# Small bf16 constants loaded as one packed fp32 array, staged in an SBUF work buffer and converted on the Vector engine

A Trainium2 kernel in raw Bass, reviewed for correctness before it was run.

## The reference

~~~python
import numpy as np
import jax
import jax.numpy as jnp
def _softmax(x, axis=-1):
    return jax.nn.softmax(x, axis=axis)
def _gelu(x):
    return jax.nn.gelu(x, approximate=True)
def _silu(x):
    return jax.nn.silu(x)
def _sigmoid(x):
    return jax.nn.sigmoid(x)
def _layernorm(x, axis=-1, eps=1e-05):
    m = jnp.mean(x, axis=axis, keepdims=True)
    v = jnp.var(x, axis=axis, keepdims=True)
    return (x - m) / jnp.sqrt(v + eps)
def _scatter_add(tgt, idx, src, axis=0):
    return tgt.at[idx].add(src)
def _segment_sum(src, seg, n):
    return jax.ops.segment_sum(src, seg, n)
kernel_name = 'mk_hybrid_d1_jaxref_r8_f56ea9'
def setup_inputs(seed: int=0):
    np.random.seed(seed)
    _w = jnp.asarray
    def _L0_attn_a_setup():
        import jax, jax.numpy as jnp
        import numpy as np
        D_MODEL = 512
        N_HEADS = 32
        HEAD_DIM = D_MODEL // N_HEADS
        CLIP_QKV = 8.0
        ALIBI_BIAS_MAX = 8.0
        LN_EPS = 1e-05
        def _alibi_slopes(n_heads: int, bias_max: float) -> jnp.ndarray:
            next_pow2 = 2 ** int(np.ceil(np.log2(n_heads)))
            m = np.arange(1, next_pow2 + 1, dtype=np.float32) * (bias_max / next_pow2)
            slopes = 1.0 / np.power(2.0, m)
            if next_pow2 != n_heads:
                slopes = np.concatenate([slopes[1::2], slopes[::2]])[:n_heads]
            return jnp.asarray(slopes)
        def _layer_norm(x, w, b):
            mu = jnp.mean(x, axis=-1, keepdims=True)
            var = jnp.mean(jnp.square(x - mu), axis=-1, keepdims=True)
            return (x - mu) * jax.lax.rsqrt(var + LN_EPS) * w + b
        key = jax.random.key(seed)
        ks = jax.random.split(key, 3)
        B, S = (1, 256)
        hidden_states = jax.random.normal(ks[0], (B, S, D_MODEL), dtype=jnp.float32)
        Wqkv = jax.random.normal(ks[1], (3 * D_MODEL, D_MODEL), dtype=jnp.float32) * 0.02
        Wout = jax.random.normal(ks[2], (D_MODEL, D_MODEL), dtype=jnp.float32) * 0.02
        return {'hidden_states': hidden_states, 'Wqkv': Wqkv, 'q_ln_w': jnp.ones((D_MODEL,), jnp.float32), 'q_ln_b': jnp.zeros((D_MODEL,), jnp.float32), 'k_ln_w': jnp.ones((D_MODEL,), jnp.float32), 'k_ln_b': jnp.zeros((D_MODEL,), jnp.float32), 'Wout': Wout}
    _L0_attn_a_in = _L0_attn_a_setup()
    def _L0_attn_b_setup():
        import jax, jax.numpy as jnp
        import numpy as np
        import math
        B, L, D, H = (32, 64, 512, 32)
        HD = D // H
        key = jax.random.key(seed)
        ks = jax.random.split(key, 9)
        s = 1.0 / math.sqrt(D)
        return {'x': jax.random.normal(ks[0], (B, L, D), jnp.float32), 'Wq': jax.random.normal(ks[1], (D, D), jnp.float32) * s, 'bq': jax.random.normal(ks[2], (D,), jnp.float32) * s, 'Wk': jax.random.normal(ks[3], (D, D), jnp.float32) * s, 'bk': jax.random.normal(ks[4], (D,), jnp.float32) * s, 'Wv': jax.random.normal(ks[5], (D, D), jnp.float32) * s, 'bv': jax.random.normal(ks[6], (D,), jnp.float32) * s, 'Wo': jax.random.normal(ks[7], (D, D), jnp.float32) * s, 'bo': jax.random.normal(ks[8], (D,), jnp.float32) * s}
    _L0_attn_b_in = _L0_attn_b_setup()
    def _L0_ffn_setup():
        import jax, jax.numpy as jnp
        import numpy as np
        BATCH, TOK, DIM, OUT = (4, 256, 512, 512)
        E, R, TOP_K = (8, 16, 2)
        SCALING = 16.0 / R
        key = jax.random.key(seed)
        ks = jax.random.split(key, 6)
        return {'x': jax.random.normal(ks[0], (BATCH, TOK, DIM), dtype=jnp.float32), 'W_base': jax.random.normal(ks[1], (OUT, DIM), dtype=jnp.float32) / np.sqrt(DIM), 'b_base': jax.random.normal(ks[2], (OUT,), dtype=jnp.float32) * 0.01, 'W_gate': jax.random.normal(ks[3], (E, DIM), dtype=jnp.float32) * 0.01, 'A': jax.random.normal(ks[4], (E, R, DIM), dtype=jnp.float32) / np.sqrt(DIM), 'B': jax.random.normal(ks[5], (OUT, OUT // OUT * R * 0 + R), dtype=jnp.float32)[None].repeat(E, 0) * 0.0 + jax.random.normal(ks[5], (E, OUT, R), dtype=jnp.float32) * 0.02}
    _L0_ffn_in = _L0_ffn_setup()
    _d = {'L0_attn_a_hidden_states': _L0_attn_a_in['hidden_states'], 'L0_attn_a_Wqkv': _L0_attn_a_in['Wqkv'], 'L0_attn_a_q_ln_w': _L0_attn_a_in['q_ln_w'], 'L0_attn_a_q_ln_b': _L0_attn_a_in['q_ln_b'], 'L0_attn_a_k_ln_w': _L0_attn_a_in['k_ln_w'], 'L0_attn_a_k_ln_b': _L0_attn_a_in['k_ln_b'], 'L0_attn_a_Wout': _L0_attn_a_in['Wout'], 'L0_attn_b_Wq': _L0_attn_b_in['Wq'], 'L0_attn_b_bq': _L0_attn_b_in['bq'], 'L0_attn_b_Wk': _L0_attn_b_in['Wk'], 'L0_attn_b_bk': _L0_attn_b_in['bk'], 'L0_attn_b_Wv': _L0_attn_b_in['Wv'], 'L0_attn_b_bv': _L0_attn_b_in['bv'], 'L0_attn_b_Wo': _L0_attn_b_in['Wo'], 'L0_attn_b_bo': _L0_attn_b_in['bo'], 'L0_ffn_W_base': _L0_ffn_in['W_base'], 'L0_ffn_b_base': _L0_ffn_in['b_base'], 'L0_ffn_W_gate': _L0_ffn_in['W_gate'], 'L0_ffn_A': _L0_ffn_in['A'], 'L0_ffn_B': _L0_ffn_in['B']}
    _x0 = _d['L0_attn_a_hidden_states']
    _d['L0_attn_a_hidden_states'] = jax.random.normal(jax.random.fold_in(jax.random.key(seed), 1), (4, 256, 512), dtype=_x0.dtype)
    del _x0
    return _d
def reference(L0_attn_a_hidden_states, L0_attn_a_Wqkv, L0_attn_a_q_ln_w, L0_attn_a_q_ln_b, L0_attn_a_k_ln_w, L0_attn_a_k_ln_b, L0_attn_a_Wout, L0_attn_b_Wq, L0_attn_b_bq, L0_attn_b_Wk, L0_attn_b_bk, L0_attn_b_Wv, L0_attn_b_bv, L0_attn_b_Wo, L0_attn_b_bo, L0_ffn_W_base, L0_ffn_b_base, L0_ffn_W_gate, L0_ffn_A, L0_ffn_B):
    def _L0_attn_a_ref(hidden_states, Wqkv, q_ln_w, q_ln_b, k_ln_w, k_ln_b, Wout):
        import jax, jax.numpy as jnp
        import numpy as np
        D_MODEL = 512
        N_HEADS = 32
        HEAD_DIM = D_MODEL // N_HEADS
        CLIP_QKV = 8.0
        ALIBI_BIAS_MAX = 8.0
        LN_EPS = 1e-05
        def _alibi_slopes(n_heads: int, bias_max: float) -> jnp.ndarray:
            next_pow2 = 2 ** int(np.ceil(np.log2(n_heads)))
            m = np.arange(1, next_pow2 + 1, dtype=np.float32) * (bias_max / next_pow2)
            slopes = 1.0 / np.power(2.0, m)
            if next_pow2 != n_heads:
                slopes = np.concatenate([slopes[1::2], slopes[::2]])[:n_heads]
            return jnp.asarray(slopes)
        def _layer_norm(x, w, b):
            mu = jnp.mean(x, axis=-1, keepdims=True)
            var = jnp.mean(jnp.square(x - mu), axis=-1, keepdims=True)
            return (x - mu) * jax.lax.rsqrt(var + LN_EPS) * w + b
        B, S, _ = hidden_states.shape
        qkv = jnp.einsum('bsd,ed->bse', hidden_states, Wqkv)
        qkv = jnp.clip(qkv, -CLIP_QKV, CLIP_QKV)
        q, k, v = jnp.split(qkv, [D_MODEL, 2 * D_MODEL], axis=-1)
        q = _layer_norm(q, q_ln_w, q_ln_b)
        k = _layer_norm(k, k_ln_w, k_ln_b)
        q = q.reshape(B, S, N_HEADS, HEAD_DIM)
        k = k.reshape(B, S, N_HEADS, HEAD_DIM)
        v = v.reshape(B, S, N_HEADS, HEAD_DIM)
        scale = HEAD_DIM ** (-0.5)
        scores = jnp.einsum('bqhd,bkhd->bhqk', q, k) * scale
        slopes = _alibi_slopes(N_HEADS, ALIBI_BIAS_MAX)
        pos = jnp.arange(S)
        rel = (pos[None, :] - pos[:, None]).astype(jnp.float32)
        scores = scores + slopes[None, :, None, None] * rel[None, None]
        causal = pos[None, :] <= pos[:, None]
        scores = jnp.where(causal[None, None], scores, jnp.float32(-1e+30))
        probs = jax.nn.softmax(scores, axis=-1)
        out = jnp.einsum('bhqk,bkhd->bqhd', probs, v).reshape(B, S, D_MODEL)
        return jnp.einsum('bsd,ed->bse', out, Wout)
    def _L0_attn_b_ref(x, Wq, bq, Wk, bk, Wv, bv, Wo, bo):
        import jax, jax.numpy as jnp
        import numpy as np
        import math
        B, L, D, H = (32, 64, 512, 32)
        HD = D // H
        b, l, d = x.shape
        h, hd = (H, HD)
        q = (x @ Wq.T + bq).reshape(b, l, h, hd).transpose(0, 2, 1, 3)
        k = (x @ Wk.T + bk).reshape(b, l, h, hd).transpose(0, 2, 1, 3)
        v = (x @ Wv.T + bv).reshape(b, l, h, hd).transpose(0, 2, 1, 3)
        scores = jnp.einsum('bhqd,bhkd->bhqk', q, k) / math.sqrt(hd)
        causal = jnp.tril(jnp.ones((l, l), bool))
        scores = jnp.where(causal, scores, -jnp.inf)
        att = jax.nn.softmax(scores, axis=-1)
        out = jnp.einsum('bhqk,bhkd->bhqd', att, v)
        out = out.transpose(0, 2, 1, 3).reshape(b, l, d)
        return out @ Wo.T + bo
    def _L0_ffn_ref(x, W_base, b_base, W_gate, A, B):
        import jax, jax.numpy as jnp
        import numpy as np
        BATCH, TOK, DIM, OUT = (4, 256, 512, 512)
        E, R, TOP_K = (8, 16, 2)
        SCALING = 16.0 / R
        result = jnp.einsum('bnd,od->bno', x, W_base) + b_base
        logits = jnp.einsum('bnd,ed->bne', x, W_gate)
        probs = jax.nn.softmax(logits.astype(jnp.float32), axis=-1)
        top_p, top_i = jax.lax.top_k(probs, TOP_K)
        top_p = top_p / jnp.sum(top_p, axis=-1, keepdims=True)
        top_p = top_p.astype(x.dtype)
        route_w = jnp.sum(jax.nn.one_hot(top_i, E, dtype=x.dtype) * top_p[..., None], axis=-2)
        h = jnp.einsum('bnd,erd->bner', x, A)
        hw = h * route_w[..., None]
        delta = jnp.einsum('bner,eor->bno', hw, B)
        return result + delta * SCALING
    x = L0_attn_a_hidden_states
    x = x + _L0_attn_a_ref(_layernorm(x, axis=-1), L0_attn_a_Wqkv, L0_attn_a_q_ln_w, L0_attn_a_q_ln_b, L0_attn_a_k_ln_w, L0_attn_a_k_ln_b, L0_attn_a_Wout)
    x = x + _L0_ffn_ref(_layernorm(x, axis=-1), L0_ffn_W_base, L0_ffn_b_base, L0_ffn_W_gate, L0_ffn_A, L0_ffn_B)
    x = x + _L0_attn_b_ref(_layernorm(x, axis=-1), L0_attn_b_Wq, L0_attn_b_bq, L0_attn_b_Wk, L0_attn_b_bk, L0_attn_b_Wv, L0_attn_b_bv, L0_attn_b_Wo, L0_attn_b_bo)
    x = x + _L0_ffn_ref(_layernorm(x, axis=-1), L0_ffn_W_base, L0_ffn_b_base, L0_ffn_W_gate, L0_ffn_A, L0_ffn_B)
    return x
_drawn_inputs = setup_inputs
def setup_inputs(seed=0):
    import zlib
    import numpy as np
    out = dict(_drawn_inputs(seed))
    spreads = {'L0_attn_a_q_ln_w': (1.0, 0.6),
     'L0_attn_a_q_ln_b': (0.0, 0.8),
     'L0_attn_a_k_ln_w': (1.0, 0.6),
     'L0_attn_a_k_ln_b': (0.0, 0.8)}
    factors = {'L0_attn_b_bq': 8.0, 'L0_attn_b_bk': 8.0, 'L0_ffn_b_base': 5.855}
    for name, (base, spread) in spreads.items():
        noise = np.random.default_rng([zlib.crc32(name.encode()), seed]).standard_normal(out[name].shape)
        drawn = base * np.exp(spread * noise) if base else spread * noise
        out[name] = jnp.asarray(drawn.astype(out[name].dtype))
    for name, factor in factors.items():
        out[name] = (out[name] * factor).astype(out[name].dtype)
    return out
~~~

## The kernel before

This version passed the check below.

Parts that the change does not touch are left out, as marked.

~~~python
from contextlib import ExitStack
import concourse.bass as bass
from concourse import mybir
F32 = mybir.dt.float32
F32R = mybir.dt.float32r
BF16 = mybir.dt.bfloat16
ALU = mybir.AluOpType
ACT = mybir.ActivationFunctionType
AX_X = mybir.AxisListType.X
P = 128
D = 512
KC = D // P
H = 32
HD = D // H
SEQ = 256
NT = SEQ // P
NB = 4
NP = H // 2
NG = NP // 4
E = 8
R = 16
STAGES = 2 * NB
HROWS = 64
EXTRA = 3 * HD
LAG = 6
PT_RING = 3
LN_EPS = 1e-5
CLIP = 8.0
def iteration_plan(g):
# ... lines 30 to 63 left out
    put(6, has_last, "h", last, 0)
    put(6, has_last, "h", last, 1)
    put(7, has_last, "route", last)
    put(8, has_next, "xt", nxt, 1)
    put(9, has_next, "expand", nxt, 0)
    put(10, has_last, "hwt", last)
    put(11, has_last, "ffn", last, 0)
    put(13, has_last, "ffn", last, 1)
    put(14, has_last, "ffn_out", last, 0)
    put(15, has_next, "qkv", nxt, 1, 0)
    put(16, has_last, "ffn_out", last, 1)
    put(17, has_next, "qkv_out", nxt, 1, 0)
    put(17, has_next, "qkv", nxt, 1, 1)
    put(19, has_next, "qkv_out", nxt, 1, 1)
    put(19, has_next, "qkv", nxt, 1, 2)
    put(21, has_next, "qkv_out", nxt, 1, 2)
    for s in range(NP + LAG + 3):
        if g < STAGES:
            add(s < NP, "s", g, s)
            if s % 4 == 0 and 4 <= s <= NP:
                add(True, "m", g, s // 4 - 1)
            p = s - LAG
            add(0 <= p < NP, "st", g, p)
        steps += fill.get(s, [])
        if g < STAGES:
            add(p >= 2 and p % 2 == 0 and p // 2 - 1 < NP // 2, "pv", g, p // 2 - 1)
            add(p >= 3 and p % 2 == 1 and (p - 3) // 2 < NP // 2 and (p - 3) // 2 >= 0, "o", g, (p - 3) // 2)
            if s == NP + LAG + 2:
                add(True, "o", g, NP // 2 - 1)
    return steps
def whole_plan():
    steps = [("ln1", 0), ("xt", 0, 0)]
    steps += [("qkv", 0, 0, n) for n in range(3)] + [("qkv_out", 0, 0, n) for n in range(3)]
    steps += [("expand", 0, 0), ("xt", 0, 1)]
    steps += [("qkv", 0, 1, n) for n in range(3)] + [("qkv_out", 0, 1, n) for n in range(3)]
    for g in range(STAGES + 1):
        steps += iteration_plan(g)
    return list(dict.fromkeys(steps))
def build(nc, x_in, consts, wqkv, wout, wbase, wgate, wlow, rows, mid, out):
    c_ident, c_bf, c_kaug, c_qaug, c_kblock, c_tri, c_fence = consts
    plan = whole_plan()
    mm_units = [s for s in plan if s[0] in ("wo", "h", "ffn", "qkv")]
    tr_units = [s for s in plan if s[0] in ("xt", "at", "x2t", "hwt", "m", "o")]
    mm_no = {s: n for n, s in enumerate(mm_units)}
    tr_no = {s: n for n, s in enumerate(tr_units)}
    with ExitStack() as ctx:
        def sb(name, shape, dt=F32):
            return ctx.enter_context(nc.sbuf_tensor(name, shape, dt))
        def sem(name):
            return ctx.enter_context(nc.semaphore(name))
        wq_h = sb("wq_h", [P, 3, KC, D], F32R)
        wq_l = sb("wq_l", [P, 3, KC, D], F32R)
        wo_h = sb("wo_h", [P, KC, D], F32R)
        wo_l = sb("wo_l", [P, KC, D], F32R)
        wb_h = sb("wb_h", [P, KC, D], F32R)
        wb_l = sb("wb_l", [P, KC, D], F32R)
        wg_h = sb("wg_h", [P, KC, E + E * R], F32R)
        wg_l = sb("wg_l", [P, KC, E + E * R], F32R)
        wl_h = sb("wl_h", [P, D], F32R)
        wl_l = sb("wl_l", [P, D], F32R)
        stage = sb("stage", [P, 2, D])
        row = sb("row", [P, 5, D])
        qt = sb("qt", [P, NP, SEQ], F32R)
        kt = sb("kt", [P, NP, SEQ], F32R)
        qa = sb("qa", [P, H, HROWS], F32R)
        ka = sb("ka", [P, H, HROWS], F32R)
        qf = sb("qf", [P, 2, D])
        vn = sb("vn", [P, NT, D])
        v = sb("v", [P, NT, H, HD + 1])
        pt = sb("pt", [P, PT_RING, 2, SEQ + P])
        xa = sb("xa", [P, NT, D])
        x2 = sb("x2", [P, NT, D])
        xt_h = sb("xt_h", [P, NT, KC, P], F32R)
        xt_l = sb("xt_l", [P, NT, KC, P], F32R)
        at_h = sb("at_h", [P, NT, KC, P], F32R)
        at_l = sb("at_l", [P, NT, KC, P], F32R)
        on = sb("on", [P, NT, D])
        ot = sb("ot", [P, SEQ])
        hs = sb("hs", [P, NT, E + E * R])
        hw_h = sb("hw_h", [P, NT, P], F32R)
        hw_l = sb("hw_l", [P, NT, P], F32R)
        ident_r = sb("ident_r", [P, P], F32R)
        ident = ident_r[:, :].bitcast(F32)
        cbf = sb("cbf", [P, 2 * P], BF16)
        nmt_f = hs[:, 0, 0:P]
        kblock = sb("kblock", [P, H, 2])
        fence = sb("fence", [P, 2, NT, 8], BF16)
        tri = sb("tri", [P, E, E], BF16)
        neg_half = sb("neg_half", [P, 2])
        st1 = sb("st1", [P, NT, 6])
        mv1 = sb("mv1", [P, NT, 2])
        ve1 = sb("ve1", [P, NT])
        rs1 = sb("rs1", [P, NT])
        st2 = sb("st2", [P, NT, 6])
        mv2 = sb("mv2", [P, NT, 2])
        ve2 = sb("ve2", [P, NT])
        rs2 = sb("rs2", [P, NT])
        stq = sb("stq", [P, 2, 6])
        mvq = sb("mvq", [P, 2, 2])
        veq = sb("veq", [P, 2])
        rsq = sb("rsq", [P, 2])
        pm = sb("pm", [P, NP, 2, 3])
        nm = sb("nm", [P, 2, 4, NT])
        nms = sb("nms", [P, NG, 2, 2, 4 * NT], F32R)
        nmt = sb("nmt", [P, P], F32R)
        rc = sb("rc", [P, NT, 4])
        mxl = sb("mxl", [P, NT])
        zl = sb("zl", [P, NT, E])
        el = sb("el", [P, NT, E])
        esum = sb("esum", [P, NT])
        erec = sb("erec", [P, NT])
        pr = sb("pr", [P, NT, E])
        gt = sb("gt", [P, NT * E, E], BF16)
        ge = sb("ge", [P, NT * E, E], BF16)
        rank = sb("rank", [P, NT, E])
        ps_s = ctx.enter_context(nc.psum_tensor("ps_s", [P, 1024], F32))
        ps_st = ctx.enter_context(nc.psum_tensor("ps_st", [P, 1024], F32))
        ps_mm = ctx.enter_context(nc.psum_tensor("ps_mm", [P, 2, D], F32))
        ps_tr = ctx.enter_context(nc.psum_tensor("ps_tr", [P, D], F32))
        ps_pv = ctx.enter_context(nc.psum_tensor("ps_pv", [P, D], F32))
        names = """const_in ident_ready kaug_ready rt2_step half_ready ones_ready nms_zeroed pv_zeroed
            stage_a stage_b stage_c wsplit_h wsplit_l row_in
            xa_in x2_in x2_bias ln1_step ln1_rstd ln1_norm xt_done xth_ready xtl_ready
            qkv_done qkv_out lnq_step lnq_rstd lnq_norm q_scaled q_ready exp_hi exp_lo aug_set
            t_done t_dve t_act v_copied s_done s_max nm_step mt_done nmt_copied mrow_in
            st_done st_exp p_masked pv_done o_copied ot_done o_rec o_norm at_done ath_ready atl_ready
            wo_done wo_out ln2_step ln2_rstd ln2_norm x2t_done x2h_ready x2l_ready x2_plus
            h_done h_out rt_step rt_exp hw_ready hwt_done hwh_ready hwl_ready ffn_done y_ready y_stored""".split()
        S = {n: sem(n) for n in names}
        def v_tile(g, t):
            return NT * g + t + 1
        reads_done = {
            "xt": lambda g, t: (S["xtl_ready"], v_tile(g, t)),
            "at": lambda g, t: (S["atl_ready"], v_tile(g, t)),
            "x2t": lambda g, t: (S["x2l_ready"], v_tile(g, t)),
            "hwt": lambda g: (S["hwl_ready"], g + 1),
            "m": lambda g, n: (S["nmt_copied"], NG * g + n + 1),
            "o": lambda g, n: (S["o_norm"], NP // 2 * g + n + 1),
            "wo": lambda g, t: (S["wo_out"], v_tile(g, t)),
            "h": lambda g, t: (S["h_out"], v_tile(g, t)),
            "ffn": lambda g, t: (S["y_ready"], v_tile(g, t)),
            "qkv": lambda g, t, n: (S["qkv_out"], 3 * NT * g + 3 * t + n + 1),
        }
        def wait_tr_free(eng, step):
            if tr_no[step] >= 1:
                prev = tr_units[tr_no[step] - 1]
                eng.wait_ge(*reads_done[prev[0]](*prev[1:]))
        def wait_mm_free(eng, step):
            if mm_no[step] >= 2:
                prev = mm_units[mm_no[step] - 2]
                eng.wait_ge(*reads_done[prev[0]](*prev[1:]))
        def mm_bank(step):
            return ps_mm[:, mm_no[step] % 2, :]
        def chunks(kind):
            big = [(wqkv[kind, n, c], wq_h[:, n, c, :], wq_l[:, n, c, :]) for n in range(3) for c in range(KC)]
            small = [(wout[kind, c], wo_h[:, c, :], wo_l[:, c, :]) for c in range(KC)]
            return big, small
        big_a, out_a = chunks(0)
        big_b, out_b = chunks(1)
        ffn_w = [(wbase[c], wb_h[:, c, :], wb_l[:, c, :]) for c in range(KC)]
        ffn_w += [(wgate[c], wg_h[:, c, :], wg_l[:, c, :]) for c in range(KC)]
        ffn_w += [(wlow, wl_h[:, :], wl_l[:, :])]
        pieces = big_a + out_a + ffn_w + big_b + out_b
        N_QKV_A = len(big_a)
        N_OUT_A = N_QKV_A + len(out_a)
        N_FFN = N_OUT_A + len(ffn_w)
        N_QKV_B = N_FFN + len(big_b)
        N_OUT_B = N_QKV_B + len(out_b)
        N_EARLY = N_QKV_A
        ring = [stage[:, 0, :], stage[:, 1, :], *(pt[:, i, :, :].rearrange("p e q -> p (e q)")[:, 0:D] for i in range(PT_RING))]
        sem_in = [sem(f"piece_in{i}") for i in range(len(ring))]
        slot_of, count_of, uses, prev_of = [], [], [0] * len(ring), []
        last_use = {}
        for n in range(len(pieces)):
            i = n % len(ring) if n < N_EARLY else n % 2
            slot_of.append(i)
            uses[i] += 1
            count_of.append(16 * uses[i])
            prev_of.append(last_use.get(i))
            last_use[i] = n
        def width(n):
            return pieces[n][0].shape[-1]
        block = ctx.enter_context(nc.Block())
        @block.sync
        def _(sp):
            def load_piece(n):
                if prev_of[n] is not None:
                    sp.wait_ge(S["wsplit_l"], prev_of[n] + 1)
                if n == N_FFN:
                    sp.wait_ge(S["qkv_done"], 3 * NT * NB)
                sp.dma_start(ring[slot_of[n]][:, 0:width(n)], pieces[n][0]).then_inc(sem_in[slot_of[n]], 16)
            def source(g):
                src = x_in if g < NB else mid
                b = g % NB
                return src[b * SEQ:(b + 1) * SEQ, :].rearrange("(t p) d -> p t d", p=P)
            sp.dma_start(xa[:, :, :], source(0)).then_inc(S["xa_in"], 16)
            load_piece(0)
            load_piece(1)
            sp.dma_start(nmt_f[:, :], c_ident).then_inc(S["const_in"], 16)
            sp.dma_start(cbf[:, :], c_bf).then_inc(S["const_in"], 16)
            sp.dma_start(kblock[:, :, :], c_kblock).then_inc(S["const_in"], 16)
            sp.dma_start(tri[:, :, :], c_tri).then_inc(S["const_in"], 16)
            sp.dma_start(fence[:, :, :, :], c_fence).then_inc(S["const_in"], 16)
            sp.dma_start(x2[:, 0, :], c_kaug).then_inc(S["const_in"], 16)
            sp.dma_start(x2[:, 1, :], c_qaug).then_inc(S["const_in"], 16)
            for n in range(2, 5):
                load_piece(n)
            for n in range(4):
                sp.dma_start(row[:, n, :], rows[n:n + 1, :].partition_broadcast(P)).then_inc(S["row_in"], 16)
            sp.dma_start(row[:, 4, :], rows[8:9, :].partition_broadcast(P)).then_inc(S["row_in"], 16)
            for n in range(5, N_FFN):
                load_piece(n)
            sp.wait_ge(S["kaug_ready"], 2)
            sp.dma_start(x2[:, :, :], source(0)).then_inc(S["x2_in"], 16)
            for step in plan:
                kind, g = step[0], step[1]
                if kind == "xt" and step[2] == 1 and g + 1 < STAGES:
                    sp.wait_ge(S["xt_done"], v_tile(g, 1))
                    if g + 1 >= NB:
                        sp.wait_ge(S["y_stored"], 16 * (g + 1 - NB + 1))
                    sp.dma_start(xa[:, :, :], source(g + 1)).then_inc(S["xa_in"], 16)
                if kind == "m":
                    n = step[2]
                    sp.wait_ge(S["nmt_copied"], NG * g + n + 1)
                    for e in range(2):
                        r0 = 32 * n + 16 * e
                        sp.dma_start(qt[HROWS * e + EXTRA:HROWS * e + EXTRA + 2, 4 * n:4 * n + 4, :]
                                     .bitcast(F32),
                                     nmt[r0:r0 + 16, :].bitcast(F32)).then_inc(S["mrow_in"], 16)
                if kind == "ffn_out" and step[2] == 1:
                    sp.wait_ge(S["y_ready"], v_tile(g, 1))
                    dst = mid if g < NB else out
                    b = g % NB
                    sp.dma_start(dst[b * SEQ:(b + 1) * SEQ, :].rearrange("(t p) d -> p t d", p=P),
                                 x2[:, :, :]).then_inc(S["y_stored"], 16)
                    if g + 1 < STAGES:
                        sp.wait_ge(S["y_stored"], 16 * (g + 1))
                        sp.dma_start(x2[:, :, :], source(g + 1)).then_inc(S["x2_in"], 16)
                if kind == "qkv_out" and g == NB - 1 and step[2:] == (1, 2):
                    sp.wait_ge(S["q_ready"], 2 * NT * NB)
                    for n in range(4):
                        sp.dma_start(row[:, n, :], rows[4 + n:5 + n, :].partition_broadcast(P))\
                          .then_inc(S["row_in"], 16)
                    for n in range(N_FFN, N_QKV_B):
                        load_piece(n)
                if kind == "wo_out" and g == NB - 1 and step[2] == 1:
                    for n in range(N_QKV_B, N_OUT_B):
                        load_piece(n)
            sp.wait_ge(S["y_stored"], 16 * STAGES)
        @block.tensor
        def _(pe):
            def split_product(dst, a_h, a_l, b_h, b_l, n_chunks, start=True, stop=True):
                todo = [(a, b, c) for c in range(n_chunks) for a, b in ((a_h, b_h), (a_h, b_l), (a_l, b_h))]
                for i, (a, b, c) in enumerate(todo):
                    ins = pe.matmul(dst, a(c), b(c), start=start and i == 0, stop=stop and i == len(todo) - 1)
                return ins
            def turn(src, parts, done):
                for c in range(parts):
                    ins = pe.transpose(ps_tr[:, c * P:(c + 1) * P], src(c), ident)
                ins.then_inc(done, 1)
            def xt(g, t):
# ... lines 325 to 353 left out
            def s_step(g, p):
# ... lines 355 to 359 left out
                for e in range(2):
                    bank = ps_s[:, e * D:(e + 1) * D]
                    pe.matmul(bank[:, 0:2 * P], cbf[:, 0:P],
                              cbf[:, P:2 * P].rearrange("p (r k) -> p r k", r=1).broadcast_to([P, 2, P]),
                              start=True, stop=False, skip_group_check=True)
                for e in range(2):
# ... lines 366 to 392 left out
            def pv_step(g, n):
# ... lines 394 to 396 left out
                k = NP // 2 * g + n
                pe.wait_ge(S["o_copied"], k) if k else pe.wait_ge(S["pv_zeroed"], 1)
                for part in range(NT):
                    for j in range(4):
# ... lines 401 to 405 left out
                        else:
                            rhs, cols = pair[:, P:2 * P], slice(P, SEQ)
                        ins = pe.matmul(ps_pv[32 * j:32 * j + HD + 1, cols], v[:, part, h, :], rhs,
                                        start=part == 0, stop=part == 1, skip_group_check=True,
                                        tile_position=(0, 32 * j))
                ins.then_inc(S["pv_done"], 1)
            def o_step(g, n):
                k = NP // 2 * g + n
                pe.wait_ge(S["o_copied"], k + 1)
                wait_tr_free(pe, ("o", g, n))
                for t in range(NT):
                    ins = pe.transpose(ps_tr[:, t * P:(t + 1) * P], ot[:, t * P:(t + 1) * P], ident)
                ins.then_inc(S["ot_done"], 1)
            def at(g, t):
                pe.wait_ge(S["o_norm"], NP // 2 * (g + 1))
                wait_tr_free(pe, ("at", g, t))
                turn(lambda c: on[:, t, c * P:(c + 1) * P], KC, S["at_done"])
            def wo(g, t):
                pe.wait_ge(S["atl_ready"], v_tile(g, t))
                wait_mm_free(pe, ("wo", g, t))
                pe.wait_ge(S["wsplit_l"], N_OUT_A if g < NB else N_OUT_B)
                split_product(mm_bank(("wo", g, t)), lambda c: at_h[:, t, c, :], lambda c: at_l[:, t, c, :],
                              lambda c: wo_h[:, c, :], lambda c: wo_l[:, c, :], KC).then_inc(S["wo_done"], 1)
            def x2t(g, t):
                pe.wait_ge(S["ln2_norm"], v_tile(g, t))
                wait_tr_free(pe, ("x2t", g, t))
                turn(lambda c: on[:, t, c * P:(c + 1) * P], KC, S["x2t_done"])
            def h_step(g, t):
                pe.wait_ge(S["x2l_ready"], v_tile(g, t))
                wait_mm_free(pe, ("h", g, t))
                pe.wait_ge(S["wsplit_l"], N_FFN)
                split_product(mm_bank(("h", g, t))[:, 0:E + E * R], lambda c: at_h[:, t, c, :],
                              lambda c: at_l[:, t, c, :], lambda c: wg_h[:, c, :], lambda c: wg_l[:, c, :], KC)\
                    .then_inc(S["h_done"], 1)
            def hwt(g):
                pe.wait_ge(S["hw_ready"], g + 1)
                wait_tr_free(pe, ("hwt", g))
                turn(lambda t: hs[:, t, E:E + E * R], NT, S["hwt_done"])
            def ffn(g, t):
                wait_mm_free(pe, ("ffn", g, t))
                dst = mm_bank(("ffn", g, t))
                split_product(dst, lambda c: at_h[:, t, c, :], lambda c: at_l[:, t, c, :],
                              lambda c: wb_h[:, c, :], lambda c: wb_l[:, c, :], KC, stop=False)
                pe.wait_ge(S["hwl_ready"], g + 1)
                split_product(dst, lambda c: hw_h[:, t, :], lambda c: hw_l[:, t, :],
                              lambda c: wl_h[:, :], lambda c: wl_l[:, :], 1, start=False)\
                    .then_inc(S["ffn_done"], 1)
            pe.wait_ge(S["const_in"], 16 * 7)
            pe.wait_ge(S["ident_ready"], 1)
            does = {"xt": xt, "qkv": qkv, "t": t_step, "s": s_step, "m": m_step, "st": st_step, "pv": pv_step,
                    "o": o_step, "at": at, "wo": wo, "x2t": x2t, "h": h_step, "hwt": hwt, "ffn": ffn}
            for step in plan:
                if step[0] in does:
                    does[step[0]](*step[1:])
        @block.scalar
        def _(act):
            def split_high(n):
                act.wait_ge(sem_in[slot_of[n]], count_of[n])
                if n == N_FFN:
                    act.wait_ge(S["qkv_done"], 3 * NT * NB)
                if n == N_QKV_B:
                    act.wait_ge(S["wo_done"], NT * NB)
                nc.scalar.activation(pieces[n][1], ring[slot_of[n]][:, 0:width(n)], ACT.Copy)\
                    .then_inc(S["wsplit_h"], 1)
            def high(dst, done, ready, n):
                act.wait_ge(done, n)
                nc.scalar.activation(dst, ps_tr[:, :].rearrange("p (c q) -> p c q", c=KC), ACT.Copy).then_inc(ready, 1)
            def xt(g, t):
                if g:
                    act.wait_ge(S["qkv_done"], 3 * NT * (g - 1) + 3 * t + 3)
                high(xt_h[:, t, :, :], S["xt_done"], S["xth_ready"], v_tile(g, t))
            def expand(g, t):
                for u, dst in enumerate((qa, ka)):
                    act.wait_ge(S["q_ready"], 2 * (NT * g + t) + u + 1)
                    k = NT * g + t
                    if k:
                        act.wait_ge(S["t_done"], 4 * k)
                    act.wait_ge(S["kaug_ready"], 2) if k == 0 else None
                    step = (2, 1)[u]
                    o = dst[:, :, 0:EXTRA + HD].rearrange("p h (r d) -> p h r d", d=HD)[:, :, 0:step + 1:step, :]
                    i = qf[:, u, :].rearrange("p (h r d) -> p h r d", h=H, r=1).broadcast_to([P, H, 2, HD])
                    nc.scalar.activation(o, i, ACT.Copy).then_inc(S["exp_hi"], 1)
            def t_step(g, t):
                for u, dst in enumerate((qt, kt)):
                    act.wait_ge(S["t_done"], 4 * (NT * g + t) + 2 * u + 2)
                    nc.scalar.activation(dst[:, 8:16, t * P:(t + 1) * P],
                                         ps_st[:, :].rearrange("p (i q) -> p i q", i=8), ACT.Copy)\
                        .then_inc(S["t_act"], 1)
            def v_copy(g):
                if g:
                    act.wait_ge(S["pv_done"], NP // 2 * g)
                else:
                    act.wait_ge(S["ones_ready"], 1)
                act.wait_ge(S["qkv_out"], 3 * NT * (g + 1))
                nc.scalar.activation(v[:, :, :, 0:HD], vn[:, :, :].rearrange("p t (h d) -> p t h d", d=HD), ACT.Copy)\
                    .then_inc(S["v_copied"], 1)
            def m_step(g, n):
# ... lines 503 to 507 left out
            def st_step(g, p):
# ... lines 509 to 515 left out
                nc.scalar.activation(pt[:, p % PT_RING, :, :],
                                     ps_st[:, :].rearrange("p (e q) -> p e q", e=2)[:, :, 0:SEQ + P], ACT.Exp, scale=HD ** -0.5)\
                    .then_inc(S["st_exp"], 1)
            def pv_step(g, n):
# ... lines 520 to 560 left out
        def _(pool):
# ... lines 562 to 566 left out
            def power(dst, src, n):
                return nc.gpsimd.tensor_tensor(dst, src, neg_half[:, 0:n], ALU.pow)
            def ln1(g):
                pool.wait_ge(S["ln1_step"], 3 * NT * (g + 1))
# ... lines 571 to 578 left out
            def qkv_out(g, t, n):
                if n < 2 and g < NB:
# ... lines 581 to 584 left out
                    pool.wait_ge(S["row_in"], 16 * 5) if k == 0 else None
                    nc.gpsimd.tensor_tensor(qf[:, n, :], qf[:, n, :], row[:, 2 * n, :], ALU.mult)\
                        .then_inc(S["q_scaled"], 1)
                    pool.wait_ge(S["q_scaled"], k + 1)
                    nc.gpsimd.tensor_tensor(qf[:, n, :], qf[:, n, :], row[:, 2 * n + 1, :], ALU.add)\
                        .then_inc(S["q_ready"], 1)
                if g == NB - 1 and (t, n) == (1, 2):
                    for k in range(N_FFN, N_QKV_B):
                        split_low(k)
            def expand(g, t):
                for u, dst in enumerate((qa, ka)):
                    k = 2 * (NT * g + t) + u
                    pool.wait_ge(S["exp_hi"], k + 1)
                    c = (HD, 2 * HD)[u]
                    nc.gpsimd.tensor_tensor(dst[:, :, c:c + HD],
                                            qf[:, u, :].rearrange("p (h d) -> p h d", d=HD),
                                            dst[:, :, 0:HD], ALU.subtract).then_inc(S["exp_lo"], 1)
                for dst, c in ((qa, 0), (ka, 1)):
                    nc.gpsimd.tensor_copy(dst[:, :, EXTRA + 8:HROWS],
                                          fence[:, c, t, :].rearrange("p (h r) -> p h r", h=1)
                                          .broadcast_to([P, H, 8]))
                if g < NB:
                    nc.gpsimd.memset(qa[:, :, EXTRA + 6:EXTRA + 8].bitcast(F32), float(t))
                    if t == 0:
                        nc.gpsimd.tensor_copy(ka[:, :, EXTRA + 6:EXTRA + 8], kblock[:, :, :])\
                            .then_inc(S["aug_set"], 1)
                    else:
# ... lines 612 to 627 left out
            def at(g, t):
                if g >= NB:
# ... lines 630 to 632 left out
                    nc.gpsimd.tensor_tensor(x2[:, t, :], x2[:, t, :], row[:, 3, :], ALU.add)\
                        .then_inc(S["x2_bias"], 1)
            nc.gpsimd.memset(neg_half[:, :], -0.5).then_inc(S["half_ready"], 1)
            pool.wait_ge(S["half_ready"], 1)
            for n in range(N_QKV_A):
                split_low(n)
# ... lines 639 to 649 left out
        def _(dve):
# ... lines 651 to 670 left out
            def qkv_out(g, t, n):
# ... lines 672 to 678 left out
                else:
                    dst = qf[:, n, :]
                    if k >= 2:
                        dve.wait_ge(S["exp_lo"], k - 1)
# ... lines 683 to 708 left out
            def m_step(g, n):
# ... lines 710 to 721 left out
                else:
                    dve.wait_ge(S["nms_zeroed"], 1)
                nc.vector.tensor_copy(nms[:, n, :, 0, :], flat).then_inc(S["nm_step"], 1)
                dve.wait_ge(S["nm_step"], k + 3)
                nc.vector.tensor_tensor(nms[:, n, :, 1, :], flat, nms[:, n, :, 0, :], ALU.subtract)\
                    .then_inc(S["nm_step"], 1)
            def o_step(g, n):
# ... lines 729 to 731 left out
                if k:
                    dve.wait_ge(S["o_norm"], k)
                nc.vector.reciprocal(rc[:, :, :], view[:, :, :, HD]).then_inc(S["o_rec"], 1)
                dve.wait_ge(S["o_rec"], k + 1)
                if g and n == 0:
                    dve.wait_ge(S["x2t_done"], NT * g)
                o = on[:, :, 4 * HD * n:4 * HD * (n + 1)].rearrange("p t (j d) -> p t j d", j=4)
                nc.vector.tensor_tensor(o, view[:, :, :, 0:HD],
                                        rc[:, :, :].rearrange("p t (j r) -> p t j r", r=1).broadcast_to([P, NT, 4, HD]),
                                        ALU.mult).then_inc(S["o_norm"], 1)
            def at(g, t):
# ... lines 743 to 766 left out
            def route(g):
                k = 8 * g
                st = S["rt_step"]
                def bc(ap):
                    return ap.rearrange("p (t r) -> p t r", r=1).broadcast_to([P, NT, E])
                dve.wait_ge(S["h_out"], NT * (g + 1))
                nc.vector.tensor_reduce(mxl[:, :], hs[:, :, 0:E], AX_X, ALU.max).then_inc(st, 1)
# ... lines 774 to 788 left out
                dve.wait_ge(st, k + 6)
                tri2 = tri[:, :, :]
                for t in range(NT):
                    ins = nc.vector.tensor_tensor(ge[:, t * E:(t + 1) * E, :], ge[:, t * E:(t + 1) * E, :], tri2,
                                                  ALU.mult)
                ins.then_inc(st, 1)
                dve.wait_ge(st, k + 7)
                nc.vector.tensor_tensor(gt[:, :, :], gt[:, :, :], ge[:, :, :], ALU.max).then_inc(st, 1)
                dve.wait_ge(st, k + 8)
                r2 = S["rt2_step"]
                k2 = 5 * g
                nc.vector.tensor_reduce(rank[:, :, :].rearrange("p t i -> p (t i)"), gt[:, :, :], AX_X, ALU.add)\
                    .then_inc(r2, 1)
                dve.wait_ge(r2, k2 + 1)
                nc.vector.scalar_tensor_tensor(pr[:, :, :].rearrange("p t i -> p (t i)"),
                                               rank[:, :, :].rearrange("p t i -> p (t i)"), 1.5,
                                               pr[:, :, :].rearrange("p t i -> p (t i)"), ALU.is_lt, ALU.mult)\
                    .then_inc(r2, 1)
                dve.wait_ge(r2, k2 + 2)
                nc.vector.tensor_reduce(esum[:, :], pr[:, :, :], AX_X, ALU.add).then_inc(r2, 1)
                dve.wait_ge(r2, k2 + 3)
                nc.vector.reciprocal(erec[:, :], esum[:, :]).then_inc(r2, 1)
                dve.wait_ge(r2, k2 + 4)
                nc.vector.tensor_tensor(pr[:, :, :], pr[:, :, :], bc(erec[:, :]), ALU.mult).then_inc(r2, 1)
                dve.wait_ge(r2, k2 + 5)
                for t in range(NT):
                    o = hs[:, t, E:E + E * R].rearrange("p (e r) -> p e r", e=E)
                    w = pr[:, t, :].rearrange("p (e r) -> p e r", r=1).broadcast_to([P, E, R])
                    ins = nc.vector.tensor_tensor(o, o, w, ALU.mult)
                ins.then_inc(S["hw_ready"], 1)
            def hwt(g):
                dve.wait_ge(S["hwh_ready"], g + 1)
                nc.vector.tensor_tensor(hw_l[:, :, :], ps_tr[:, 0:NT * P].rearrange("p (t q) -> p t q", t=NT),
                                        hw_h[:, :, :], ALU.subtract).then_inc(S["hwl_ready"], 1)
            def ffn_out(g, t):
                dve.wait_ge(S["ffn_done"], v_tile(g, t))
                dve.wait_ge(S["x2_plus"], v_tile(g, t))
                nc.vector.tensor_tensor(x2[:, t, :], mm_bank(("ffn", g, t)), x2[:, t, :], ALU.add)\
                    .then_inc(S["y_ready"], 1)
            nc.vector.memset(ps_pv[:, :], 0.0).then_inc(S["pv_zeroed"], 1)
            nc.vector.memset(v[:, :, :, HD:HD + 1], 1.0).then_inc(S["ones_ready"], 1)
            nc.vector.memset(nms[:, :, :, :, :].bitcast(F32), 0.0).then_inc(S["nms_zeroed"], 1)
            dve.wait_ge(S["const_in"], 16 * 7)
            nc.vector.tensor_copy(ident_r[:, :], nmt_f[:, :]).then_inc(S["ident_ready"], 1)
            nc.vector.tensor_copy(ka[:, :, EXTRA:HROWS], x2[:, 0, :].rearrange("p (h r) -> p h r", h=H))\
                .then_inc(S["kaug_ready"], 1)
            nc.vector.tensor_copy(qa[:, :, EXTRA:HROWS], x2[:, 1, :].rearrange("p (h r) -> p h r", h=H))\
                .then_inc(S["kaug_ready"], 1)
            does = {"ln1": ln1, "xt": xt, "qkv_out": qkv_out, "t": t_step, "s": s_step, "m": m_step, "o": o_step,
                    "at": at, "wo_out": wo_out, "ln2": ln2, "x2t": x2t, "h": h_step, "route": route, "hwt": hwt,
                    "ffn_out": ffn_out}
            for step in plan:
                if step[0] == "x2t":
                    x2t_norm(*step[1:])
                if step[0] in does:
                    does[step[0]](*step[1:])
def constants():
    import numpy as np
    import ml_dtypes
    def high(a):
        m, e = np.frexp(a.astype(np.float64))
        return np.ldexp(np.rint(m * 4096) / 4096, e).astype(np.float32)
    ident = np.eye(P, dtype=np.float32)
    q, k = np.arange(P)[:, None], np.arange(P)[None, :]
    mask = np.where(k > q, -1e30, 0.0).astype(np.float32)
    cbf = np.concatenate([ident, mask], 1).astype(ml_dtypes.bfloat16)
    m = np.arange(1, H + 1, dtype=np.float32) * np.float32(8.0 / H)
    slope = (1.0 / np.power(np.float32(2.0), m)).astype(np.float32)
    root = np.float32(HD ** 0.5)
    kaug = np.zeros((P, H, HD), np.float32)
    qaug = np.zeros((P, H, HD), np.float32)
    pos = np.arange(P, dtype=np.float32)[:, None]
    kaug[:, :, 0:2] = 1.0
    a = (slope[None, :] * pos).astype(np.float32) * root
    kaug[:, :, 2] = high(a)
    kaug[:, :, 3] = a - high(a)
    qaug[:, :, 2:4] = 1.0
    s4 = slope * root
    kaug[:, :, 4] = -high(s4)
    kaug[:, :, 5] = -(s4 - high(s4))
    qaug[:, :, 4:6] = pos[:, :, None]
    kblock = np.zeros((P, H, 2), np.float32)
    kblock[:, :, 0] = -high(s4) * P
    kblock[:, :, 1] = -(s4 - high(s4)) * P
    blk = (np.arange(NT)[None, :] * P + np.arange(P)[:, None]) // 32
    n8 = np.arange(8)
    fence = np.zeros((P, 2, NT, 8), np.float32)
    fence[:, 0] = blk[:, :, None] < n8
    fence[:, 1] = np.where(blk[:, :, None] == n8, -(2.0 ** 100), 0.0)
    tri = np.broadcast_to(np.tril(np.ones((E, E), np.float32), -1)[None], (P, E, E))
    return [ident, cbf, kaug.reshape(P, H * HD), qaug.reshape(P, H * HD), kblock, np.ascontiguousarray(tri).astype(ml_dtypes.bfloat16),
            fence.astype(ml_dtypes.bfloat16)]
def kernel(**inputs):
    import numpy as np
    import concourse.bacc as bacc
    from concourse.bass_utils import run_bass_kernel_spmd as run
    nc = bacc.Bacc("TRN2", target_bir_lowering=False, num_devices=1)
    i = {k: np.asarray(a) for k, a in inputs.items()}
    arrays = {}
    def given(name, a):
        a = np.ascontiguousarray(a)
        arrays[name] = a
        return nc.dram_tensor(name, a.shape, mybir.dt.from_np(a.dtype), kind="ExternalInput").ap()
    def turned(w):
        return w.T.reshape(KC, P, -1)
    x = given("x", i["L0_attn_a_hidden_states"].reshape(NB * SEQ, D))
    consts = [given(f"const{n}", a) for n, a in enumerate(constants())]
    a3 = i["L0_attn_a_Wqkv"].reshape(3, D, D)
    b3 = np.stack([i["L0_attn_b_Wq"], i["L0_attn_b_Wk"], i["L0_attn_b_Wv"]])
    wqkv = given("wqkv", np.stack([np.stack([turned(w) for w in ws]) for ws in (a3, b3)]))
    wout = given("wout", np.stack([turned(i["L0_attn_a_Wout"]), turned(i["L0_attn_b_Wo"])]))
    wbase = given("wbase", turned(i["L0_ffn_W_base"]))
    wgate = given("wgate", turned(np.concatenate([i["L0_ffn_W_gate"], i["L0_ffn_A"].reshape(E * R, D)])))
    wlow = given("wlow", i["L0_ffn_B"].transpose(0, 2, 1).reshape(E * R, D))
    rows = given("rows", np.stack([i["L0_attn_a_q_ln_w"], i["L0_attn_a_q_ln_b"], i["L0_attn_a_k_ln_w"],
                                   i["L0_attn_a_k_ln_b"], i["L0_attn_b_bq"], i["L0_attn_b_bk"],
                                   i["L0_attn_b_bv"], i["L0_attn_b_bo"], i["L0_ffn_b_base"]]))
    mid = nc.dram_tensor("mid", (NB * SEQ, D), F32, kind="Internal").ap()
    out = nc.dram_tensor("out", (NB * SEQ, D), F32, kind="ExternalOutput").ap()
    build(nc, x, consts, wqkv, wout, wbase, wgate, wlow, rows, mid, out)
    r = run(nc, [arrays], core_ids=[0])
    return r.results[0]["out"].reshape(NB, SEQ, D)
~~~

## The change

The identity, the triangular mask, the fence table and the rank tie-break table used to arrive as three separate bf16 inputs with three small DMAs. They are now packed into one fp32 array, loaded with a single DMA into the still idle `qf[:, 0, :]`, and cast into the resident bf16 tiles by three Vector-engine copies. The mask value becomes `-(2.0 ** 100)`, so every packed constant is exact in bf16. A new semaphore `small_ready` tells the Tensor engine when the converted tiles exist.

~~~diff
--- before.py
+++ after.py
@@ -99,9 +99,9 @@
     for g in range(STAGES + 1):
         steps += iteration_plan(g)
     return list(dict.fromkeys(steps))
 def build(nc, x_in, consts, wqkv, wout, wbase, wgate, wlow, rows, mid, out):
-    c_ident, c_bf, c_kaug, c_qaug, c_kblock, c_tri, c_fence = consts
+    c_ident, c_small, c_kaug, c_qaug, c_kblock = consts
     plan = whole_plan()
     mm_units = [s for s in plan if s[0] in ("wo", "h", "ffn", "qkv")]
     tr_units = [s for s in plan if s[0] in ("xt", "at", "x2t", "hwt", "m", "o")]
     mm_no = {s: n for n, s in enumerate(mm_units)}
@@ -180,9 +180,9 @@
         ps_st = ctx.enter_context(nc.psum_tensor("ps_st", [P, 1024], F32))
         ps_mm = ctx.enter_context(nc.psum_tensor("ps_mm", [P, 2, D], F32))
         ps_tr = ctx.enter_context(nc.psum_tensor("ps_tr", [P, D], F32))
         ps_pv = ctx.enter_context(nc.psum_tensor("ps_pv", [P, D], F32))
-        names = """const_in ident_ready kaug_ready rt2_step half_ready ones_ready nms_zeroed pv_zeroed
+        names = """const_in small_ready ident_ready kaug_ready rt2_step half_ready ones_ready nms_zeroed pv_zeroed
             stage_a stage_b stage_c wsplit_h wsplit_l row_in
             xa_in x2_in x2_bias ln1_step ln1_rstd ln1_norm xt_done xth_ready xtl_ready
             qkv_done qkv_out lnq_step lnq_rstd lnq_norm q_scaled q_ready exp_hi exp_lo aug_set
             t_done t_dve t_act v_copied s_done s_max nm_step mt_done nmt_copied mrow_in
@@ -259,12 +259,10 @@
             sp.dma_start(xa[:, :, :], source(0)).then_inc(S["xa_in"], 16)
             load_piece(0)
             load_piece(1)
             sp.dma_start(nmt_f[:, :], c_ident).then_inc(S["const_in"], 16)
-            sp.dma_start(cbf[:, :], c_bf).then_inc(S["const_in"], 16)
+            sp.dma_start(qf[:, 0, 0:c_small.shape[-1]], c_small).then_inc(S["const_in"], 16)
             sp.dma_start(kblock[:, :, :], c_kblock).then_inc(S["const_in"], 16)
-            sp.dma_start(tri[:, :, :], c_tri).then_inc(S["const_in"], 16)
-            sp.dma_start(fence[:, :, :, :], c_fence).then_inc(S["const_in"], 16)
             sp.dma_start(x2[:, 0, :], c_kaug).then_inc(S["const_in"], 16)
             sp.dma_start(x2[:, 1, :], c_qaug).then_inc(S["const_in"], 16)
             for n in range(2, 5):
                 load_piece(n)
@@ -449,10 +447,11 @@
                 pe.wait_ge(S["hwl_ready"], g + 1)
                 split_product(dst, lambda c: hw_h[:, t, :], lambda c: hw_l[:, t, :],
                               lambda c: wl_h[:, :], lambda c: wl_l[:, :], 1, start=False)\
                     .then_inc(S["ffn_done"], 1)
-            pe.wait_ge(S["const_in"], 16 * 7)
+            pe.wait_ge(S["const_in"], 16 * 5)
             pe.wait_ge(S["ident_ready"], 1)
+            pe.wait_ge(S["small_ready"], 1)
             does = {"xt": xt, "qkv": qkv, "t": t_step, "s": s_step, "m": m_step, "st": st_step, "pv": pv_step,
                     "o": o_step, "at": at, "wo": wo, "x2t": x2t, "h": h_step, "hwt": hwt, "ffn": ffn}
             for step in plan:
                 if step[0] in does:
@@ -827,10 +826,14 @@
                     .then_inc(S["y_ready"], 1)
             nc.vector.memset(ps_pv[:, :], 0.0).then_inc(S["pv_zeroed"], 1)
             nc.vector.memset(v[:, :, :, HD:HD + 1], 1.0).then_inc(S["ones_ready"], 1)
             nc.vector.memset(nms[:, :, :, :, :].bitcast(F32), 0.0).then_inc(S["nms_zeroed"], 1)
-            dve.wait_ge(S["const_in"], 16 * 7)
+            dve.wait_ge(S["const_in"], 16 * 5)
             nc.vector.tensor_copy(ident_r[:, :], nmt_f[:, :]).then_inc(S["ident_ready"], 1)
+            nc.vector.tensor_copy(cbf[:, :], qf[:, 0, 0:2 * P])
+            nc.vector.tensor_copy(fence[:, :, :, :].rearrange("p c t r -> p (c t r)"), qf[:, 0, 2 * P:2 * P + 32])
+            nc.vector.tensor_copy(tri[:, :, :].rearrange("p i j -> p (i j)"), qf[:, 0, 2 * P + 32:2 * P + 96])\
+                .then_inc(S["small_ready"], 1)
             nc.vector.tensor_copy(ka[:, :, EXTRA:HROWS], x2[:, 0, :].rearrange("p (h r) -> p h r", h=H))\
                 .then_inc(S["kaug_ready"], 1)
             nc.vector.tensor_copy(qa[:, :, EXTRA:HROWS], x2[:, 1, :].rearrange("p (h r) -> p h r", h=H))\
                 .then_inc(S["kaug_ready"], 1)
@@ -843,16 +846,14 @@
                 if step[0] in does:
                     does[step[0]](*step[1:])
 def constants():
     import numpy as np
-    import ml_dtypes
     def high(a):
         m, e = np.frexp(a.astype(np.float64))
         return np.ldexp(np.rint(m * 4096) / 4096, e).astype(np.float32)
     ident = np.eye(P, dtype=np.float32)
     q, k = np.arange(P)[:, None], np.arange(P)[None, :]
-    mask = np.where(k > q, -1e30, 0.0).astype(np.float32)
-    cbf = np.concatenate([ident, mask], 1).astype(ml_dtypes.bfloat16)
+    mask = np.where(k > q, -(2.0 ** 100), 0.0).astype(np.float32)
     m = np.arange(1, H + 1, dtype=np.float32) * np.float32(8.0 / H)
     slope = (1.0 / np.power(np.float32(2.0), m)).astype(np.float32)
     root = np.float32(HD ** 0.5)
     kaug = np.zeros((P, H, HD), np.float32)
@@ -875,10 +876,10 @@
     fence = np.zeros((P, 2, NT, 8), np.float32)
     fence[:, 0] = blk[:, :, None] < n8
     fence[:, 1] = np.where(blk[:, :, None] == n8, -(2.0 ** 100), 0.0)
     tri = np.broadcast_to(np.tril(np.ones((E, E), np.float32), -1)[None], (P, E, E))
-    return [ident, cbf, kaug.reshape(P, H * HD), qaug.reshape(P, H * HD), kblock, np.ascontiguousarray(tri).astype(ml_dtypes.bfloat16),
-            fence.astype(ml_dtypes.bfloat16)]
+    small = np.concatenate([ident, mask, fence.reshape(P, -1), tri.reshape(P, -1)], 1)
+    return [ident, small, kaug.reshape(P, H * HD), qaug.reshape(P, H * HD), kblock]
 def kernel(**inputs):
     import numpy as np
     import concourse.bacc as bacc
     from concourse.bass_utils import run_bass_kernel_spmd as run
~~~

## The check

The check is the build for the chip, then a run in the instruction-level simulator with its race detector on. The run must end, and the outputs must be finite and agree with the reference within bounds. The ways it can end:

A. it passes
B. a data race: two accesses to the same memory (SBUF, PSUM or DRAM) that nothing orders, a PSUM bank conflict among them
C. a semaphore race: a wait that different increments can meet, or an increment or clear that is not ordered with a wait and can change what the wait sees
D. deadlock or hang: instructions wait on each other for ever, whether the build finds the cycle, the simulator stops, or the run times out
E. NaN or inf turns up in an output or on the way
F. wrong values: finite, but they differ from the reference by more than the check allows
G. a read of memory that was never written or still holds another tile's data, or an access out of bounds
H. the build refuses the kernel: no space, an operand or instruction that the hardware rules do not allow, or a check of the builder such as low-precision accumulation
I. the chip stops the program with an error

## The review, before the run

**Packing and shapes.** `small` concatenates `ident` (128), `mask` (128), `fence.reshape(P, -1)` (2·2·8 = 32) and `tri.reshape(P, -1)` (64), which is 352 columns. `qf[:, 0, :]` holds 512. The copies read 0:256, 256:288 and 288:352, in the order of the concatenation. The flattenings `"p c t r -> p (c t r)"` and `"p i j -> p (i j)"` match numpy's row-major reshape. All of `cbf`, `fence` and `tri` is written. `constants()` returns five arrays, `consts` unpacks five, and no use of `ml_dtypes` is left.

**DMA dtype.** Source and destination of the packed load are both fp32. The Trainium skill's DMA page allows a cast during DMA only from GpSimd, so doing the cast on the Vector engine is right for a load issued from SP.

**`const_in` counts.** Five DMAs increment it: ident, small, kblock, kaug and qaug. Their total is 80. Both visible waits became `16 * 5`, the full total, so no partial count can satisfy them early. A leftover `16 * 7` in unshown code would hang, but GpSimd gets its constants through `kaug_ready` and `exp_hi`, and ScalarE through `kaug_ready`. Neither needs such a wait.

**`cbf`: Vector writes, Tensor reads in `s_step`.** The Tensor engine now runs `pe.wait_ge(S["small_ready"], 1)` before its first step. The increment sits on the third copy, while `cbf` is written by the first. The Vector queue is in order, and `route` in the passing version relies on the same form (only the last `ins` carries `then_inc`).

**`fence`: Vector writes, GpSimd reads in `expand`.** GpSimd has no direct wait on `small_ready`. It waits `exp_hi`, which ScalarE raises for k = 0 only after `kaug_ready` reaches 2. Both `kaug_ready` increments come after the fence copy in Vector order, so the path is closed. Later trips inherit it.

**`tri`: Vector writes, Vector reads in `route`.** The Trainium skill's VectorE page warns that program order alone does not protect a same-engine read after write. Here `route` waits `h_out`, which depends on Tensor work issued after its `small_ready` wait, so the copy has completed.

**`qf[:, 0, :]` reuse.** This place deserves the least trust, since the staging area is a live work buffer. Its next writer is the Vector engine's `qkv_out(0, 0, 0)`, where the guard `if k >= 2` skips the `exp_lo` wait. That step consumes a `qkv` product, which the Tensor engine produces only after `small_ready`, and it is on the engine that did the copies. The DMA write is ordered before it by `const_in` at 80. GpSimd scales `qf` and ScalarE expands it only after that Vector write. Nothing touches `qf` before the load, because the weight ring uses only `stage` and `pt`.

**Deadlock.** Before `small_ready`, the Vector engine runs three memsets and waits only on the five DMAs. SP issues these before any `load_piece` with a predecessor (`load_piece(5)` is the first). The Tensor engine's extra wait therefore adds no cycle. One more semaphore stays below the 256 on the core, of which some are reserved.

**`hs`, `x2` and `ident_r`.** Their loads and copies are unchanged. `kaug_ready` rises later by three short copies, which only delays the `x2` load.

**Numerics.** 0, 1 and -2^100 are exact in bf16. The mask changes from about -1e30 to -1.27e30. Where fence and mask overlap the sum is -2^101, far inside fp32 range. Each query row keeps its diagonal key, so no row maximum is a masked value. No code shown depends on the old mask constant. The product `I.T @ mask` keeps its layout.

**Build rules.** The copies are plain SBUF-to-SBUF fp32-to-bf16 casts with contiguous free dimensions and element-aligned starts. There is no reduction and no PSUM access.

Chances: A 93%, B 2%, C 0.5%, D 1.5%, E 0.5%, F 1%, G 0.5%, H 0.9%, I 0.1%.

Forecast: A

## The result

The version passed the check.

## Which parts matter

Each of these was run through the same check:

- the change without its part at lines 831 to 833 (from `dve.wait_ge(S["const_in"], 16 * 7)`) of the kernel before: deadlocked ("DeadlockException: Deadlock detected! / simulate(): machine quiescent with 31 timeline(s) still parked — deadlock: /   core 0 I-298: parked on SemWait { wait: SyncWait { sync_type: semaphore, id: 102, ant_name: Some("ident_ready"), wait_mode: sem_ge_imm, wait_value: Some(1), wait_reg: None }, receive_overhead_ns: 12 }")

## Why

The change holds because the counts, the ready signals and the packed layout were moved together. One run with a part left out confirms the count; the other points rest on reading.

**Count on `const_in`.** SP now issues five loads that raise it by 16 each: ident, small, kblock, kaug and qaug, 80 in all. Both waits printed above ask for `16 * 5`. Since 80 is the full total, five loads in flight on one semaphore cannot satisfy it early.

The run without the part at `dve.wait_ge(S["const_in"], 16 * 7)` shows the slip. In Vector order, that wait stands before the copy into `ident_r` that raises `ident_ready`. In Tensor order, the wait for 80 comes first, then `pe.wait_ge(S["ident_ready"], 1)`. With the old number, the Vector engine wants 112 while only 80 can arrive, so its copy never runs. The Tensor engine gets past 80 and waits for the Vector engine. The tool's parked `SemWait` on `ident_ready` with value 1 fits exactly. Only one of the 31 parked timelines is printed, so the Vector wait itself is inferred.

**`cbf`, Vector to Tensor.** The old wait on `const_in` covered `cbf` because a DMA wrote it. Now the Vector engine writes it, so `pe.wait_ge(S["small_ready"], 1)` carries the order. The increment sits on the last of the three copies in one in-order queue. Without that wait the first `s_step` would have no wait naming the `cbf` copy; whether another chain would still order it is not run.

**`fence`, Vector to GpSimd.** No wait names `small_ready` here. The chain is longer: the fence copy stands before both `kaug_ready` copies, ScalarE waits `act.wait_ge(S["kaug_ready"], 2)` when k is 0, raises `exp_hi`, and GpSimd waits `exp_hi` before it copies from `fence`. Moving the fence copy below the two `kaug_ready` copies would break this chain; whether the `q_ready` wait in the same ScalarE step would still order it is not run.

**`tri`, Vector to Vector.** `route` first waits `h_out`, which follows Tensor work issued after `small_ready`, so the third copy has completed.

**`qf[:, 0, :]` as staging area.** The load lands before the copies by `const_in` at 80. The next visible writer is the Vector engine's own `qkv_out`, which depends on a `qkv` product that the Tensor engine starts only after `small_ready`. The early weight ring uses `stage` and `pt`, so nothing visible shares these bytes in the meantime.

**Layout and numbers.** The concatenation gives 128 + 128 + 32 + 64 = 352 columns, and the copies read 0:256, 256:288 and 288:352. Exchanging `fence` and `tri` in the concatenation alone would give finite wrong tables (not run). The values 0, 1 and -2^100 are zero or, up to sign, powers of two, exact in bf16. Mask plus fence reaches at most 2^101 in size, well inside fp32, and every row keeps its diagonal key unmasked.

**Not settled.** The omitted part holds both the new count and the three copies, and the count stops that run first. So no run shows the copies or the `small_ready` wait to be needed separately. The effect of the mask value alone is also not run.

## On a chip

The pass leaves open whether the copies' results are visible on a chip to readers covered only by a later instruction's semaphore. The Trainium skill's page "VectorE: DVE Perf Modes" says a directly following Vector instruction can read stale data without a semaphore, but that one intervening operation removed this in its measurements, which cover readers on the same engine and not on other engines; here the readers of `cbf`, `fence` and `tri` all come behind the completion of the same or a later Vector copy. No chip run is shown.

## The review in hindsight

The review forecast A, and that is the result. Its deciding step was the count: it listed the five incrementing DMAs, made the total 80, and checked that both visible waits were lowered to it. It also said that a leftover `16 * 7` would hang, which the run with the Vector part left out bears out.

It then followed each converted tile to its own reader instead of taking `small_ready` to cover everything. That mattered for `fence`, whose reader on GpSimd has no wait on that semaphore and is ordered through `kaug_ready` and `exp_hi`; the `q_ready` wait in ScalarE's `expand` may order it as well. The staging buffer, which it named as the place of least trust, was closed through the dependence of `qkv_out` on Tensor work.

There is no real flaw in the argument. Its statement that no code depends on the old mask constant is limited to the code shown, and it says so.

## What to carry to other kernels

When loads that share a semaphore are merged, recount the increments and change every wait on every engine: a wait left at an old total that the increments no longer reach never passes, and the tool may name a different engine's wait further down the chain. For a DMA semaphore with several loads in flight, the Trainium skill's page "DMA: Bandwidth & Descriptors" makes only the full total meaningful. When a tile's writer moves from a DMA to a compute engine, trace each reader to a wait that follows the new writer.
